# A change to a kernel

A Trainium2 kernel in raw Bass for eight cores. Each change is traced through the code before it is run; then its result is given, and at the end why.

## The inputs

From the reference program:

~~~python
kernel_name = 'mk_seq_preln_d1_jaxref_1024_73b811'
def setup_inputs(seed: int = 0):
    np.random.seed(seed)
    _w = jnp.asarray
    def _L0_attn_setup():
        import jax, jax.numpy as jnp
        import numpy as np
        B, S, D = (2, 2048, 1024)
        H, DH = (16, 64)
        WINDOW = 128
        key = jax.random.key(seed)
        k1, k2, k3 = jax.random.split(key, 3)
        x = jax.random.normal(k1, (B, S, D), dtype=jnp.float32)
        w_qkv = jax.random.normal(k2, (D, 3 * D), dtype=jnp.float32) * (1.0 / np.sqrt(D))
        w_out = jax.random.normal(k3, (D, D), dtype=jnp.float32) * (1.0 / np.sqrt(D))
        return {'x': x, 'w_qkv': w_qkv, 'w_out': w_out}
    _L0_attn_in = _L0_attn_setup()
    def _L0_ffn_setup():
        import jax, jax.numpy as jnp
        import numpy as np
        QB = 127.0
        EPS = 1e-05
        def _ste(x, q):
            return x + jax.lax.stop_gradient(q - x)
        def bitlinear(x, W, b):
            w_scale = jnp.clip(jnp.mean(jnp.abs(W)), EPS, None)
            Wq = _ste(W, jnp.clip(jnp.round(W / w_scale), -1.0, 1.0) * w_scale)
            x_scale = jnp.clip(jnp.max(jnp.abs(x), axis=-1, keepdims=True), EPS, None)
            xq = _ste(x, jnp.clip(jnp.round(x * (QB / x_scale)), -QB - 1.0, QB) * (x_scale / QB))
            return jnp.einsum('bnd,hd->bnh', xq, Wq) + b
        key = jax.random.key(seed)
        k0, k1, k2 = jax.random.split(key, 3)
        B, N, D = (8, 4096, 1024)
        H = int(D * 4.0)
        x = jax.random.normal(k0, (B, N, D), dtype=jnp.float32)
        W1 = jax.random.normal(k1, (H, D), dtype=jnp.float32) * 0.02
        b1 = jnp.zeros((H,), dtype=jnp.float32)
        W2 = jax.random.normal(k2, (D, H), dtype=jnp.float32) * 0.02
        b2 = jnp.zeros((D,), dtype=jnp.float32)
        return {'x': x, 'W1': W1, 'b1': b1, 'W2': W2, 'b2': b2}
    _L0_ffn_in = _L0_ffn_setup()
    _d = {
        "L0_attn_x": _L0_attn_in["x"],
        "L0_attn_w_qkv": _L0_attn_in["w_qkv"],
        "L0_attn_w_out": _L0_attn_in["w_out"],
        "L0_ffn_W1": _L0_ffn_in["W1"],
        "L0_ffn_b1": _L0_ffn_in["b1"],
        "L0_ffn_W2": _L0_ffn_in["W2"],
        "L0_ffn_b2": _L0_ffn_in["b2"],
    }
    _x0 = _d["L0_attn_x"]
    _d["L0_attn_x"] = jax.random.normal(jax.random.fold_in(jax.random.key(seed), 1), (16, 2048, 1024), dtype=_x0.dtype)
    del _x0
    return _d
~~~

## The kernel

This version passes the check below. Parts that the changes do not touch are left out, as marked.

~~~python
import numpy as np
import ml_dtypes
from contextlib import ExitStack
import concourse.bass as bass
import concourse.mybir as mybir
from concourse.bass_utils import run_bass_kernel_spmd
F32 = mybir.dt.float32
# ... lines 8 to 13 stand in the diff
B, S, D = 16, 2048, 1024
NCORES = 8
SEQ_PC = B // NCORES
T = 128
TPS = S // T
DC = D // 128
HN, DH = 16, 64
HF = 4096
NEG = -1.0e9
RND = 1536.0
BIG = 3.0e38
_SB_BASE = 16640
_SB_TOP = 229376
# ... lines 27 to 32 left out
def _build(nt):
    ntok = nt * T
    nstep = 4 * nt
    nc = bass.Bass("TRN2", target_bir_lowering=False)
    x_d = nc.dram_tensor("xc", [ntok, D], F32, kind="ExternalInput").ap()
    wqkv_d = nc.dram_tensor("wqkv", [D, 3 * D], F32, kind="ExternalInput").ap()
    wout_d = nc.dram_tensor("wout", [D, D], F32, kind="ExternalInput").ap()
    w1_d = nc.dram_tensor("w1t", [D, HF], F32, kind="ExternalInput").ap()
    w2_d = nc.dram_tensor("w2t", [HF, D], F32, kind="ExternalInput").ap()
# ... lines 42 to 48 stand in the diff
    cur = [_SB_BASE]
    def sb(name, n, dt, at=None):
        o = cur[0] if at is None else at
        o = (o + 31) & ~31
        h = nc._state.alloc_sbuf_tensor_at(name, [128, n], dt, offset=o)
        if at is None:
# ... lines 55 to 64 stand in the diff
    rstd2 = sb("rstd2", nt, F32)
    rsum = sb("rsum", 2 * nt, F32)
    cells = [sb("cells0", 48, F32), sb("cells1", 48, F32)]
    lnc = [sb("lnc0", 18, F32), sb("lnc1", 18, F32)]
    fqc = [sb("fqc0", 8, F32), sb("fqc1", 8, F32)]
    fhc = [sb("fhc0", 8, F32), sb("fhc1", 8, F32)]
    absc = sb("absc", 64, F32)
    W0 = (cur[0] + 63) & ~63
    cur[0] = W0
# ... lines 74 to 80 left out
    A2 = cur[0]
    xr = [sb("xr%d" % i, D, F32) for i in range(5)]
    xln = sb("xln", D, BF16)
    xlnT = [sb("xlnT%d" % i, D, BF16) for i in range(2)]
# ... lines 85 to 87 left out
    msc = [sb("msc%d" % i, D, F32) for i in range(2)]
    probs = [sb("probs%d" % i, D, BF16) for i in range(2)]
    PT = [sb("PT%d" % i, D, BF16) for i in range(2)]
# ... lines 91 to 97 stand in the diff
    assert cur[0] <= _SB_TOP, cur[0]
# ... lines 99 to 119 stand in the diff
            return ctx.enter_context(nc.psum_tensor(name, [128, n], dt)).ap()
        sc = [ps("sc0", 512, F32), ps("sc1", 512, F32)]
# ... lines 122 to 128 stand in the diff
            s = _Sem(name)
            s.h = ctx.enter_context(nc.semaphore(name))
            SEMS.append(s)
            return s
# ... lines 133 to 142 stand in the diff
        d_xt = sem("dT")
        d_tq = [sem("dQ%d" % i) for i in range(4)]
        QUEUE = {"pe": [], "dve": [], "act": [], "pool": [], "sp": []}
        def op(q, fn, waits=(), sig=True):
            s = ESEM[q] if sig else None
            QUEUE[q].append(([w for w in waits if w is not None], fn, s, 1))
            if s is None:
                return None
            s.n += 1
            return (s, s.n)
        def dma(q, out, in_, s, waits=()):
            QUEUE[q].append((
                [w for w in waits if w is not None],
                lambda e: e.dma_start(out=out, in_=in_), s, 16))
            s.n += 16
            return (s, s.n)
        def dma_tr(out, in_, s, waits=()):
            o = out.rearrange("p (c k) -> p c k", c=8)
            QUEUE["sp"].append((
                [w for w in waits if w is not None],
                lambda e: e.dma_start_transpose(out=o, in_=in_), s, 16))
            s.n += 16
            return (s, s.n)
        def mm(out, lhsT, rhs, start, stop, waits=(), sig=False):
            return op("pe", lambda e: e.matmul(out=out, lhsT=lhsT, rhs=rhs,
                                               start=start, stop=stop),
                      waits, sig)
        def tr(out, in_, ident, waits=(), sig=False):
            return op("pe", lambda e: e.transpose(out=out, in_=in_,
                                                  identity=ident), waits, sig)
        def act(out, in_, func, waits=(), bias=None, scale=None, accum=None):
# ... lines 174 to 182 left out
        def ts(q, out, in0, s1, s2, op0, op1=None, waits=()):
            if op1 is None:
                return op(q, lambda e: e.tensor_scalar(
                    out=out, in0=in0, scalar1=s1, scalar2=None, op0=op0), waits)
            return op(q, lambda e: e.tensor_scalar(
                out=out, in0=in0, scalar1=s1, scalar2=s2, op0=op0, op1=op1),
                waits)
        def tt(q, out, in0, in1, o, waits=()):
            return op(q, lambda e: e.tensor_tensor(out=out, in0=in0, in1=in1,
                                                   op=o), waits)
        def stt(out, in0, s, in1, op0, op1, waits=(), accum=None):
# ... lines 194 to 197 left out
            return op("dve", lambda e: e.scalar_tensor_tensor(
                out=out, in0=in0, scalar=s, in1=in1, op0=op0, op1=op1,
                accum_out=accum), waits)
        def red(out, in_, o, waits=(), absv=False):
            return op("dve", lambda e: e.tensor_reduce(
                out=out, in_=in_, axis=AX.X, op=o, apply_absolute_value=absv),
                waits)
        def recip(out, in_, waits=()):
            return op("dve", lambda e: e.reciprocal(out=out, in_=in_), waits)
        def vcopy(out, in_, waits=()):
            return op("dve", lambda e: e.tensor_copy(out=out, in_=in_), waits)
        def memset(q, ap_, val):
            return op(q, lambda e: e.memset(ap_, val))
        tk = {}
        def tok(*key):
            return tk.get(key if len(key) > 1 else key[0])
        tfree = [None, None]
        tturn = [0]
        def tbank():
            i = tturn[0]
            tturn[0] = 1 - i
# ... lines 219 to 225 stand in the diff
            s = t % 5
            tk["x", t] = dma("sp", xr[s], x_d[t * T:(t + 1) * T, :], d_x[s],
                             [tok("spill", t - 5), tok("sq", t - 5)])
        load_x(0)
        dma("sp", identb, identb_d, d_const)
# ... lines 231 to 241 left out
        npc = len(pieces)
        piece_ld = {}
        def piece_load(i):
            src, dst, key = pieces[i]
            piece_ld[i] = dma("sp", wst[i % 16], src, d_wst[i % 16],
                              [tok("cast", i - 16)])
        def piece_cast(i):
            src, dst, key = pieces[i]
# ... lines 250 to 253 left out
            else:
                v = act(dst, wst[i % 16], AF.Copy, w)
                tk[key + ("a",)] = v
            tk["cast", i] = v
        for i in range(16):
            piece_load(i)
# ... lines 260 to 274 stand in the diff
            for h in range(2):
# ... lines 276 to 310 stand in the diff
            w = [tok("xlnT", t), ffree[half], tok("w", g, "v"),
                 tok("w", g, "a")]
            for pr in range(4):
                col = g * D + (half * 4 + pr) * 128
                for c in range(DC):
# ... lines 316 to 321 left out
        def qk_ev(t, g, half):
            if g == 0:
                dst = qT[t % 2][:, half * 512:(half + 1) * 512]
            else:
                o = (t % 3) * D + half * 512
                dst = kT[:, o:o + 512]
# ... lines 328 to 331 left out
        def v_pe(t, half):
# ... lines 333 to 341 left out
        def v_ev(t, half):
            ffree[half] = act(vh[t % 3][:, half * 512:(half + 1) * 512],
                              fb[half], AF.Copy,
                              [tok("V", t, half), tok("AV", 4 * (t - 2) + 3)])
            tk["vh", t, half] = ffree[half]
# ... lines 347 to 354 left out
        def s_pe(j):
# ... lines 356 to 359 left out
            for pp in range(2):
                pr = 2 * c + pp
                for o in range(2):
                    p = mm(sc[o][:, pp * 256:pp * 256 + n],
# ... lines 364 to 366 left out
                           sig=(pp == 1 and o == 1))
# ... lines 368 to 394 left out
        def ex(j, hh):
# ... lines 396 to 399 left out
            v = act(probs[j % 2][:, hh * 256:hh * 256 + n],
                    msc[j % 2][:, hh * 256:hh * 256 + n], AF.Exp,
                    [tok("ttr", j, hh), tok("T", j - 2), tok("rcp", t - 2, 1)],
                    bias=cl[:, col:col + 1], scale=-1.0,
                    accum=cl[:, 16 + col:17 + col])
            if hh == 3:
                tk["EXP", j] = v
        def t_pe(j):
# ... lines 408 to 414 stand in the diff
                    i = hh * 2 + k
                    p = tr(tb[b][:, i * 128:(i + 1) * 128],
                           probs[j % 2][:, i * 128:(i + 1) * 128], identb, w,
                           sig=(hh == 3 and k == nb - 1))
# ... lines 419 to 432 stand in the diff
                blocks = [t]
            elif t % 3 == 0:
# ... lines 435 to 440 left out
            for hh in range(4):
                h = 4 * c + hh
                for k, bt in enumerate(blocks):
                    i = hh * 2 + k
                    p = mm(av[:, h * 64:(h + 1) * 64],
# ... lines 446 to 448 left out
                           sig=(hh == 3 and k == len(blocks) - 1))
                    w = ()
            tk["AV", j] = p
        def norm(t, half):
# ... lines 453 to 457 left out
            r = cl[:, 32 + 8 * half:40 + 8 * half]
            tk["N", t, half] = tt(
                "dve",
                attn[:, half * 512:(half + 1) * 512].rearrange(
                    "p (h d) -> p h d", h=8),
# ... lines 463 to 483 stand in the diff
            for c in range(DC):
                o = c * D + half * 512
                p = mm(dst, attnT[:, c * 128:(c + 1) * 128], wout[:, o:o + 512],
                       c == 0, c == DC - 1, w if c == 0 else (),
                       sig=(c == DC - 1))
            tk["O", t, half] = p
        def resid(t, half, src):
            x = xr[t % 5][:, half * 512:(half + 1) * 512]
            v = stt(x, src, 1.0, x, ALU.mult, ALU.add,
                    [tok("O", t, half), tok("xln", t)],
                    accum=rsum[:, 2 * t + half:2 * t + half + 1])
            tk["R", t, half] = v
            return v
        def ln2_sum(t):
            a = tt("dve", rsum[:, 2 * t:2 * t + 1], rsum[:, 2 * t:2 * t + 1],
                   rsum[:, 2 * t + 1:2 * t + 2], ALU.add,
                   [tok("R", t, 0), tok("R", t, 1)])
            tk["nmean", t] = ts("dve", nmean[:, t:t + 1],
                                rsum[:, 2 * t:2 * t + 1], -1.0 / D, None,
                                ALU.mult, waits=[a])
        def ln2_sq(t):
            tk["sq", t] = act(junk, xr[t % 5], AF.Square,
                              [tok("R", t, 0), tok("R", t, 1),
                               tok("nmean", t)],
                              bias=nmean[:, t:t + 1],
                              accum=ssq[:, t:t + 1])
        def spill(t):
            tk["spill", t] = dma("pool", x1_d[t * T:(t + 1) * T, :], xr[t % 5],
                                 d_sp[t % 5],
                                 [tok("R", t, 0), tok("R", t, 1)])
        def ln2_rstd(t0, t1):
            a = act(rstd2[:, t0:t1], ssq[:, t0:t1], AF.Ln,
                    [tok("sq", t1 - 1), tok("konst")], scale=1.0 / D,
                    bias=c_eps)
            a = act(rstd2[:, t0:t1], rstd2[:, t0:t1], AF.Exp, [a], scale=-0.5)
            for t in range(t0, t1):
                tk["rstd2", t] = a
        tasks = [("a1", i) for i in range(32)]
# ... lines 522 to 524 left out
        tasks += [("q2", i) for i in range(32)]
        ntask = len(tasks)
        task_ld = {}
        def task_src(kind, i):
            if kind in ("a1", "q1"):
# ... lines 530 to 544 stand in the diff
            a = ts("dve", wsc[:, o:o + 1], tbf[b][:, 0:1], 1.0 / (HF * D), 1e-5,
                   ALU.mult, ALU.max, [p])
            tfree[b] = a
            ts("dve", wsc[:, o + 1:o + 2], wsc[:, o:o + 1], 0.5, None,
               ALU.mult, waits=[a])
            ts("dve", wsc[:, o + 2:o + 3], wsc[:, o:o + 1], -0.5, None,
# ... lines 551 to 564 stand in the diff
                    o = (i // 4) * HF + (i % 4) * D
# ... lines 566 to 594 stand in the diff
                    [tok("xc", t), tok("hb", t - 2, 7)], absv=True)
            a = ts("dve", c[:, 1:2], c[:, 0:1], rstd2[:, t:t + 1], 1e-5,
                   ALU.mult, ALU.max, [a, tok("rstd2", t)])
            r = recip(c[:, 2:3], c[:, 1:2], [a])
            r = ts("dve", c[:, 3:4], c[:, 2:3], rstd2[:, t:t + 1], 127.0,
                   ALU.mult, ALU.mult, [r])
# ... lines 601 to 633 stand in the diff
                fhc[t % 2][:, r:r + 1], hbuf[:, r * 1024:(r + 1) * 1024],
                ALU.max, [tok("gelu", t, 2 * r + 1), tok("out", t - 2)],
                absv=True)
        def fh(t):
            c = fhc[t % 2]
            a = red(c[:, 4:5], c[:, 0:4], ALU.max, [tok("hmax", t, 3)])
            a = ts("dve", c[:, 4:5], c[:, 4:5], 1e-5, None, ALU.max, waits=[a])
            r = recip(c[:, 5:6], c[:, 4:5], [a])
            tk["fh", t] = ts("dve", c[:, 6:7], c[:, 5:6], 127.0, None,
                             ALU.mult, waits=[r])
            tk["s2", t] = ts("dve", c[:, 7:8], c[:, 4:5], wsc[:, 8:9], None,
                             ALU.mult, waits=[a, tok("thr", 1)])
        def rnd(t, r):
# ... lines 647 to 653 stand in the diff
                                hq[:, r * 1024:(r + 1) * 1024], -RND, None,
                                ALU.add, waits=[tok("rnd", t, r)])
        def tq(t, r):
            tk["hqT", t, r] = dma_tr(hqT[:, r * 1024:(r + 1) * 1024],
                                     hqb[:, r * 1024:(r + 1) * 1024], d_tq[r],
                                     [tok("hq", t, r), tok("W2", t - 1)])
        def w2_pe(t, k0, k1):
            p = None
            for k in range(k0, k1):
# ... lines 663 to 667 left out
                for n in range(2):
                    p = mm(av[:, n * 512:(n + 1) * 512],
                           hqT[:, k * 128:(k + 1) * 128],
                           W2q[:, k * D + n * 512:k * D + (n + 1) * 512],
                           k == 0, k == 31, w, sig=(k == 31 and n == 1))
                    w = ()
            if k1 == 32:
                tk["W2", t] = p
        def out(t):
# ... lines 677 to 866 stand in the diff
            def body(eng):
                seen = {}
# ... lines 869 to 879 left out
        with nc.Block() as block:
# ... lines 881 to 884 left out
            block.sync(run("sp"))
    mybir.codegen_inst_isa_subclasses(nc)
# ... lines 887 to 899 stand in the diff
    x = np.ascontiguousarray(np.asarray(L0_attn_x, dtype=np.float32))
    wqkv = np.ascontiguousarray(np.asarray(L0_attn_w_qkv, dtype=np.float32))
    wout = np.ascontiguousarray(np.asarray(L0_attn_w_out, dtype=np.float32))
    w1t = np.ascontiguousarray(np.asarray(L0_ffn_W1, dtype=np.float32).T)
# ... lines 904 to 910 stand in the diff
    nc = _NC_CACHE[nt]
    in_maps = []
    for c in range(NCORES):
        xs = np.ascontiguousarray(
# ... lines 915 to 921 stand in the diff
    return np.concatenate(
        [r["y"].reshape(SEQ_PC, S, D) for r in res.results], axis=0)
~~~

## The check

Each version is built for the chip and then run in the instruction-level simulator with its race detector on. The run must end, and the outputs must be finite and agree with the reference within bounds. A version can fail by a data race, a semaphore race, a deadlock, NaN or inf, wrong values, a read of memory that it has not written, or a refusal by the build. The simulator fills memory that was never written with NaN and refuses most reads of bytes that still belong to an earlier tile.

## Change 1, to the kernel above

~~~diff
--- before.py
+++ after.py
@@ -8,6 +8,7 @@
 BF16 = mybir.dt.bfloat16
 F16 = mybir.dt.float16
 F8 = mybir.dt.float8e4
+U8 = mybir.dt.uint8
 AF = mybir.ActivationFunctionType
 ALU = mybir.AluOpType
 AX = mybir.AxisListType
@@ -42,7 +43,6 @@
     b1_d = nc.dram_tensor("b1", [HF], F32, kind="ExternalInput").ap()
     b2_d = nc.dram_tensor("b2", [D], F32, kind="ExternalInput").ap()
     identb_d = nc.dram_tensor("identb", [128, 128], BF16, kind="ExternalInput").ap()
-    identh_d = nc.dram_tensor("identh", [128, 128], F16, kind="ExternalInput").ap()
     masks_d = nc.dram_tensor("masks", [128, 384], F32, kind="ExternalInput").ap()
     y_d = nc.dram_tensor("y", [ntok, D], F32, kind="ExternalOutput").ap()
     x1_d = nc.dram_tensor("x1sp", [ntok, D], F32, kind="Internal").ap()
@@ -55,10 +55,9 @@
             cur[0] = o + n * mybir.dt.size(dt)
         return h.ap()
     identb = sb("identb", 128, BF16)
-    identh = sb("identh", 128, F16)
     masks = sb("masks", 384, F32)
     konst = sb("konst", 8, F32)
-    c_eps, c_rnd, c_nrnd = konst[:, 0:1], konst[:, 1:2], konst[:, 2:3]
+    c_eps, c_rnd = konst[:, 0:1], konst[:, 1:2]
     wsc = sb("wsc", 12, F32)
     nmean = sb("nmean", nt, F32)
     ssq = sb("ssq", nt, F32)
@@ -91,7 +90,9 @@
     attn = sb("attn", D, BF16)
     attnT = sb("attnT", D, BF16)
     stg = [sb("stg%d" % i, D, F32) for i in range(2)]
-    tern = sb("tern", D, BF16)
+    stg += [sb("stg%d" % i, D, F32, at=W0 + 48 * 1024 + (i - 2) * 4096)
+            for i in range(2, 6)]
+    tern = [sb("tern%d" % i, D, U8) for i in range(2)]
     junk = sb("junk", D, BF16)
     ones = sb("ones", 128, F32, at=cur[0])
     cur[0] += 512
@@ -99,21 +100,19 @@
     cur[0] = A0
     b1b = sb("b1b", HF, F32)
     b2b = sb("b2b", D, F32)
-    x1r = [sb("x1r%d" % i, D, F32) for i in range(4)]
-    xcb = [sb("xcb%d" % i, D, F32) for i in range(2)]
-    xq = sb("xq", D, F16)
-    xqT = sb("xqT", D, BF16)
+    hbuf = sb("hbuf", HF, F32)
+    hb = [sb("hb%d" % i, 512, F32) for i in range(4)]
     assert cur[0] <= A1, cur[0]
     cur[0] = A1
-    hbuf = sb("hbuf", HF, F32)
-    assert cur[0] <= A2
-    cur[0] = A2
-    hb = [sb("hb%d" % i, 512, F32) for i in range(4)]
     hq = sb("hq", HF, F16)
     hqT = sb("hqT", HF, BF16)
-    yb = [sb("yb%d" % i, D, F32) for i in range(2)]
-    assert cur[0] <= _SB_TOP
-    xqb = xq.bitcast(BF16)
+    assert cur[0] <= A2
+    x1r = [xr[2], xr[3], xr[4], xr[0]]
+    xcb = stg[0:2]
+    xq = xln.bitcast(F16)
+    xqT = xlnT[0]
+    yb = msc
+    xqb = xln
     hqb = hq.bitcast(BF16)
     with ExitStack() as ctx:
         def ps(name, n, dt):
@@ -122,7 +121,6 @@
         av = ps("av", 1024, F32)
         fb = [ps("f0", 512, F32), ps("f1", 512, F32)]
         tb = [ps("tA", 1024, BF16), ps("tB", 1024, BF16)]
-        tbh = [tb[0].bitcast(F16), tb[1].bitcast(F16)]
         tbf = [tb[0].bitcast(F32), tb[1].bitcast(F32)]
         SEMS = []
         def sem(name):
@@ -133,10 +131,12 @@
         ESEM = {"pe": sem("sP"), "dve": sem("sV"), "act": sem("sA"),
                 "pool": sem("sG")}
         d_const = sem("dC")
-        d_bias = sem("dB")
+        d_bias = [sem("dB%d" % i) for i in range(5)]
+        d_xlnT = [sem("dU%d" % i) for i in range(2)]
+        d_at = sem("dA")
         d_wst = [sem("dW%d" % i) for i in range(16)]
         d_x = [sem("dX%d" % i) for i in range(5)]
-        d_stg = [sem("dS%d" % i) for i in range(2)]
+        d_stg = [sem("dS%d" % i) for i in range(6)]
         d_sp = [sem("dP%d" % i) for i in range(5)]
         d_x1 = [sem("dL%d" % i) for i in range(4)]
         d_y = [sem("dY%d" % i) for i in range(2)]
@@ -219,7 +219,6 @@
             return i
         k1 = memset("pool", c_eps, 1e-5)
         k1 = memset("pool", c_rnd, RND)
-        k1 = memset("pool", c_nrnd, -RND)
         tk["konst"] = k1
         tk["ones"] = memset("pool", ones, 1.0)
         def load_x(t):
@@ -260,15 +259,13 @@
             if i == 1:
                 load_x(1)
             if i == 3:
-                dma("sp", identh, identh_d, d_const, [tk["cb"]])
-                tk["ch"] = (d_const, d_const.n)
-                dma("sp", masks, masks_d, d_const, [tk["ch"]])
+                dma("sp", masks, masks_d, d_const, [tk["cb"]])
                 tk["cm"] = (d_const, d_const.n)
             if i == 7:
                 load_x(2)
             if i == 11:
                 load_x(3)
-        def ln1(t):
+        def ln1_stats(t):
             x = xr[t % 5]
             c = lnc[t % 2]
             a = None
@@ -276,35 +273,28 @@
                 a = op("dve", lambda e, o=c[:, 6 * h:6 * h + 6],
                        i=x[:, h * 512:(h + 1) * 512]: e.bn_stats(out=o, in_=i),
                        [tok("x", t), tok("xln", t - 2), tok("ln", t - 2)])
-            a = op("dve", lambda e: e.bn_aggr(out=c[:, 12:14], in_=c[:, 0:12]),
-                   [a])
-            b = act(c[:, 14:15], c[:, 13:14], AF.Ln, [a, tok("konst")],
-                    bias=c_eps)
-            b = act(c[:, 15:16], c[:, 14:15], AF.Exp, [b], scale=-0.5)
-            tk["ln", t] = b
-            v = op("dve", lambda e: e.scalar_tensor_tensor(
+            tk["mv", t] = op("dve", lambda e: e.bn_aggr(
+                out=c[:, 12:14], in_=c[:, 0:12]), [a])
+        def ln1_rstd(t):
+            c = lnc[t % 2]
+            b = act(c[:, 14:15], c[:, 13:14], AF.Ln,
+                    [tok("mv", t), tok("konst")], bias=c_eps)
+            tk["ln", t] = act(c[:, 15:16], c[:, 14:15], AF.Exp, [b],
+                              scale=-0.5)
+        def ln1_nmr(t):
+            c = lnc[t % 2]
+            tk["nmr", t] = op("dve", lambda e: e.scalar_tensor_tensor(
                 out=c[:, 16:17], in0=c[:, 12:13], scalar=-1.0,
-                in1=c[:, 15:16], op0=ALU.mult, op1=ALU.mult), [b])
-            tk["nmr", t] = v
+                in1=c[:, 15:16], op0=ALU.mult, op1=ALU.mult), [tok("ln", t)])
         def xln_(t):
             c = lnc[t % 2]
             tk["xln", t] = ts("pool", xln, xr[t % 5], c[:, 15:16], c[:, 16:17],
                               ALU.mult, ALU.add,
                               [tok("nmr", t), tok("ln", t), tok("x", t),
-                               tok("X", t - 1)])
-        def x_pe(t):
-            b = tbank()
-            for c in range(DC):
-                p = tr(tb[b][:, c * 128:(c + 1) * 128],
-                       xln[:, c * 128:(c + 1) * 128], identb,
-                       [tok("xln", t), tfree[b], tok("cb")] if c == 0 else (),
-                       sig=(c == DC - 1))
-            tk["X", t] = p
-            tk["xb", t] = b
-        def x_ev(t):
-            b = tk["xb", t]
-            tk["xlnT", t] = tfree[b] = act(
-                xlnT[t % 2], tb[b], AF.Copy, [tok("X", t), tok("V", t - 2, 1)])
+                               tok("xlnT", t - 1)])
+        def x_tr(t):
+            tk["xlnT", t] = dma_tr(xlnT[t % 2], xln, d_xlnT[t % 2],
+                                   [tok("xln", t), tok("V", t - 2, 1)])
         ffree = [None, None]
         def qk_pe(t, g, half):
             p = None
@@ -408,7 +398,7 @@
             t = j // 4
             nb = 1 if t % TPS == 0 else 2
             b = tbank()
-            w = [tok("EXP", j), tfree[b]]
+            w = [tok("EXP", j), tfree[b], tok("cb")]
             p = None
             for hh in range(4):
                 for k in range(nb):
@@ -419,14 +409,16 @@
                     w = ()
             tk["T", j] = p
             tk["tbk", j] = b
-        def pt_ev(j):
+        def pt_ev(j, on_act=False):
             b = tk["tbk", j]
             if (j // 4) % TPS == 0:
                 o = PT[j % 2].rearrange("p (h n) -> p h n", h=4)[:, :, 0:128]
                 i = tb[b].rearrange("p (h n) -> p h n", h=4)[:, :, 0:128]
             else:
                 o, i = PT[j % 2], tb[b]
-            tk["PT", j] = tfree[b] = vcopy(o, i, [tok("T", j), tok("AV", j - 2)])
+            w = [tok("T", j), tok("AV", j - 2)]
+            tk["PT", j] = tfree[b] = (act(o, i, AF.Copy, w) if on_act
+                                      else vcopy(o, i, w))
         def av_pe(j):
             t, c = j // 4, j % 4
             if t % TPS == 0:
@@ -463,21 +455,11 @@
                 av[:, half * 512:(half + 1) * 512].rearrange(
                     "p (h d) -> p h d", h=8),
                 r.unsqueeze(2).to_broadcast([128, 8, 64]), ALU.mult,
-                [a, tok("AV", 4 * t + 2 * half + 1), tok("AT", t - 1)])
-        def at_pe(t):
-            b = tbank()
-            p = None
-            for c in range(DC):
-                p = tr(tb[b][:, c * 128:(c + 1) * 128],
-                       attn[:, c * 128:(c + 1) * 128], identb,
-                       [tok("N", t, 0), tok("N", t, 1), tfree[b]]
-                       if c == 0 else (), sig=(c == DC - 1))
-            tk["AT", t] = p
-            tk["ab", t] = b
-        def at_ev(t):
-            b = tk["ab", t]
-            tk["attnT", t] = tfree[b] = act(
-                attnT, tb[b], AF.Copy, [tok("AT", t), tok("O", t - 1, 1)])
+                [a, tok("AV", 4 * t + 2 * half + 1), tok("attnT", t - 1)])
+        def at_tr(t):
+            tk["attnT", t] = dma_tr(attnT, attn, d_at,
+                                    [tok("N", t, 0), tok("N", t, 1),
+                                     tok("O", t - 1, 1)])
         def o_pe(t, half, dst, free):
             w = [tok("attnT", t), free, tok("w", 3, "v"), tok("w", 3, "a")]
             p = None
@@ -530,15 +512,23 @@
                 return w1_d[(i // 4) * 128:(i // 4 + 1) * 128,
                             (i % 4) * D:(i % 4 + 1) * D]
             return w2_d[i * 128:(i + 1) * 128, :]
+        def slot(n):
+            return n % 6 if n < 96 else n % 2
+        last_user = {}
+        prior = {}
+        for n in range(ntask):
+            prior[n] = last_user.get(slot(n))
+            last_user[slot(n)] = n
         def task_load(n):
-            if n < ntask:
-                kind, i = tasks[n]
-                task_ld[n] = dma("sp", stg[n % 2], task_src(kind, i),
-                                 d_stg[n % 2], [tok("task", n - 2)])
+            kind, i = tasks[n]
+            k = slot(n)
+            task_ld[n] = dma("sp", stg[k], task_src(kind, i), d_stg[k],
+                             [tok("task", prior[n]), tok("w", 3, "a"),
+                              tok("w", 3, "v")])
         def scale_pe(g):
             b = tbank()
             v = red(wsc[:, 10 + g:11 + g], absc[:, 32 * g:32 * g + 32],
-                    ALU.add, [tok("abs", g)])
+                    ALU.add, [tok("absa", g), tok("absv", g)])
             p = mm(tbf[b][:, 0:1], ones, wsc[:, 10 + g:11 + g], True, True,
                    [v, tfree[b], tok("ones")], sig=True)
             o = 5 * g
@@ -551,14 +541,25 @@
                ALU.mult, waits=[a])
             tk["thr", g] = ts("dve", wsc[:, o + 3:o + 4], wsc[:, o:o + 1],
                               1.0 / 127.0, None, ALU.mult, waits=[a])
+        def task_pool(n):
+            kind, i = tasks[n]
+            g = 0 if kind[1] == "1" else 1
+            tk["tern", n] = ts("pool", tern[n % 2], stg[slot(n)],
+                               wsc[:, 5 * g + 2:5 * g + 3], None, ALU.is_lt,
+                               waits=[task_ld[n], tok("thr", g),
+                                      tok("ternq", n % 2)])
         def task_run(n):
             kind, i = tasks[n]
-            s = stg[n % 2]
+            s = stg[slot(n)]
             g = 0 if kind[1] == "1" else 1
             if kind[0] == "a":
-                v = act(s, s, AF.Abs, [task_ld[n]],
-                        accum=absc[:, 32 * g + i:32 * g + i + 1])
-                tk["abs", g] = v
+                a = absc[:, 32 * g + i:32 * g + i + 1]
+                if n < 32 and n % 2 == 0:
+                    v = red(a, s, ALU.add, [task_ld[n]], absv=True)
+                    tk["absv", g] = v
+                else:
+                    v = act(s, s, AF.Abs, [task_ld[n]], accum=a)
+                    tk["absa", g] = v
                 tk["task", n] = v
             else:
                 if g == 0:
@@ -566,29 +567,38 @@
                     dst = W1q[:, o:o + D]
                 else:
                     dst = W2q[:, i * D:(i + 1) * D]
-                a = ts("dve", tern, s, wsc[:, 5 * g + 2:5 * g + 3], None,
-                       ALU.is_lt, waits=[task_ld[n], tok("thr", g),
-                                         tok("tern")])
                 v = op("dve", lambda e, th=wsc[:, 5 * g + 1:5 * g + 2]:
                        e.scalar_tensor_tensor(
-                           out=dst, in0=s, scalar=th, in1=tern, op0=ALU.is_gt,
-                           op1=ALU.subtract, saturate=False),
-                       [a, tok("w", 3, "a"), tok("w", 3, "v")])
-                tk["tern"] = v
+                           out=dst, in0=s, scalar=th, in1=tern[n % 2],
+                           op0=ALU.is_gt, op1=ALU.subtract, saturate=False),
+                       [tok("tern", n), tok("w", 3, "a"), tok("w", 3, "v")]
+                       + [tok("task", k) for k in range(90, 96) if g == 1])
+                tk["ternq", n % 2] = v
                 tk["task", n] = v
                 tk["wq", g] = v
-            task_load(n + 2)
-        def load_x1(t, waits=()):
+        def load_x1(t):
             s = t % 4
             tk["x1", t] = dma("sp", x1r[s], x1_d[t * T:(t + 1) * T, :], d_x1[s],
-                              [tok("spill", t), tok("out", t - 4)] + list(waits))
-        def front_pool(t):
+                              [tok("spill", t), tok("out", t - 4)] +
+                              ([tok("spill", nt - 5 + t),
+                                tok("sq", nt - 5 + t)] if t < 4 else []))
+        def load_bias(i):
+            if i < 4:
+                tk["b1", i] = dma("sp", b1b[:, i * D:(i + 1) * D],
+                                  b1_d[i * D:(i + 1) * D].partition_broadcast(
+                                      128), d_bias[i], [tok("V", nt - 1, 1)])
+            else:
+                tk["b2"] = dma("sp", b2b, b2_d.partition_broadcast(128),
+                               d_bias[4], [tok("V", nt - 1, 1)])
+        def front_pool(t, waits=()):
+            tk["xc", t] = ts("pool", xcb[t % 2], x1r[t % 4], nmean[:, t:t + 1],
+                             None, ALU.add,
+                             waits=[tok("x1", t), tok("nmean", t),
+                                    tok("xq", t - 2)] + list(waits))
+        def add_bias(t):
             x = x1r[t % 4]
-            a = ts("pool", xcb[t % 2], x, nmean[:, t:t + 1], None, ALU.add,
-                   waits=[tok("x1", t), tok("nmean", t), tok("xq", t - 2)])
-            tk["xc", t] = a
             tk["xbias", t] = tt("pool", x, x, b2b, ALU.add,
-                                [tok("bias"), a])
+                                [tok("b2"), tok("xc", t)])
         def front_dve(t):
             c = fqc[t % 2]
             a = red(c[:, 0:1], xcb[t % 2], ALU.max,
@@ -601,33 +611,40 @@
             tk["dq", t] = ts("dve", c[:, 4:5], c[:, 1:2], wsc[:, 3:4], None,
                              ALU.mult, waits=[a, tok("thr", 0)])
             a = ts("dve", xq, xcb[t % 2], c[:, 3:4], RND,
-                   ALU.mult, ALU.add, [r, tok("xqT", t - 1)])
+                   ALU.mult, ALU.add,
+                   [r, tok("xqT", t - 1) if t else tok("xlnT", nt - 1)])
             tk["xq", t] = ts("dve", xqb, xq, -RND, None, ALU.add, waits=[a])
         def xt(t):
             tk["xqT", t] = dma_tr(xqT, xqb, d_xt,
-                                  [tok("xq", t), tok("W1", t - 1, 7)])
+                                  [tok("xq", t), tok("W1", t - 1, 7),
+                                   tok("V", nt - 2, 1)])
         ub = [sc[0], sc[1], fb[0], fb[1]]
         ufree = [None] * 4
+        def ubank(t, u):
+            return (2, 3, 2, 3, 2, 3, 0, 1)[u] if t == 0 else u % 4
         def w1_pe(t, u):
-            w = [tok("xqT", t), ufree[u % 4], tok("wq", 0)]
+            b = ubank(t, u)
+            w = [tok("xqT", t), ufree[b], tok("wq", 0)]
             p = None
             for c in range(DC):
                 o = c * HF + u * 512
-                p = mm(ub[u % 4], xqT[:, c * 128:(c + 1) * 128],
+                p = mm(ub[b], xqT[:, c * 128:(c + 1) * 128],
                        W1q[:, o:o + 512], c == 0, c == DC - 1,
                        w if c == 0 else (), sig=(c == DC - 1))
             tk["W1", t, u] = p
         def pre_gelu(t, u):
             c = fqc[t % 2]
-            tk["hb", t, u] = ufree[u % 4] = stt(
-                hb[u % 4], ub[u % 4], c[:, 4:5], b1b[:, u * 512:(u + 1) * 512],
+            b = ubank(t, u)
+            tk["hb", t, u] = ufree[b] = stt(
+                hb[u % 4], ub[b], c[:, 4:5], b1b[:, u * 512:(u + 1) * 512],
                 ALU.mult, ALU.add,
-                [tok("W1", t, u), tok("dq", t), tok("bias"),
+                [tok("W1", t, u), tok("dq", t), tok("b1", u // 2),
+                 tok("V", nt - 1, 1),
                  tok("gelu", t, u - 4) if u >= 4 else tok("gelu", t - 1, u + 4)])
         def gelu(t, u):
             tk["gelu", t, u] = act(
                 hbuf[:, u * 512:(u + 1) * 512], hb[u % 4], AF.Gelu,
-                [tok("hb", t, u), tok("hmax", t - 1, u // 2),
+                [tok("hb", t, u), tok("V", nt - 1, 1), tok("hmax", t - 1, u // 2),
                  tok("rnd", t - 1, u // 2)])
         def hmax(t, r):
             tk["hmax", t, r] = red(
@@ -647,7 +664,7 @@
             tk["rnd", t, r] = act(
                 hq[:, r * 1024:(r + 1) * 1024],
                 hbuf[:, r * 1024:(r + 1) * 1024], AF.Identity,
-                [tok("fh", t), tok("hqT", t - 1, r)],
+                [tok("fh", t), tok("hqT", t - 1, r), tok("O", nt - 1, 1)],
                 bias=c_rnd, scale=fhc[t % 2][:, 6:7])
         def unoff(t, r):
             tk["hq", t, r] = ts("dve", hqb[:, r * 1024:(r + 1) * 1024],
@@ -677,190 +694,241 @@
             tk["out", t] = stt(yb[t % 2], av, fhc[t % 2][:, 7:8], x1r[t % 4],
                                ALU.mult, ALU.add,
                                [tok("W2", t), tok("s2", t), tok("xbias", t),
-                                tok("y", t - 2)])
+                                tok("y", t - 2), tok("EXP", nstep - 1)])
             tk["y", t] = dma("sp", y_d[t * T:(t + 1) * T, :], yb[t % 2],
                              d_y[t % 2], [tok("out", t)])
-        ln1(0)
+        ln1_stats(0)
+        ln1_rstd(0)
+        ln1_nmr(0)
         xln_(0)
+        x_tr(0)
         for i in range(8):
             piece_cast(i)
-        x_pe(0)
-        x_ev(0)
-        ln1(1)
-        for i in range(16, npc):
-            piece_load(i) if i < 24 else None
-            if i - 8 < 16:
-                piece_cast(i - 8)
-        qk_pe(0, 0, 0)
-        qk_ev(0, 0, 0)
-        qk_pe(0, 0, 1)
-        qk_ev(0, 0, 1)
+        ln1_stats(1)
+        ln1_rstd(1)
+        ln1_nmr(1)
         xln_(1)
-        qk_pe(0, 1, 0)
-        qk_ev(0, 1, 0)
-        qk_pe(0, 1, 1)
-        qk_ev(0, 1, 1)
+        x_tr(1)
+        for i in range(16, 24):
+            piece_load(i)
+        for i in range(8, 16):
+            piece_cast(i)
+        for g in range(2):
+            for h in range(2):
+                qk_pe(0, g, h)
+                qk_ev(0, g, h)
         for i in range(24, npc):
             piece_load(i)
         for i in range(16, 24):
             piece_cast(i)
         s_pe(0)
         ttr(0)
-        v_pe(0, 0)
-        v_ev(0, 0)
-        v_pe(0, 1)
-        v_ev(0, 1)
-        x_pe(1)
-        x_ev(1)
-        ln1(2)
-        xln_(2)
+        for h in range(2):
+            v_pe(0, h)
+            v_ev(0, h)
+        ln1_stats(2)
         for hh in range(4):
             ex(0, hh)
         load_x(4)
-        task_load(0)
-        task_load(1)
         for i in range(24, npc):
             piece_cast(i)
-        tn = [0]
-        def unit(t, c, h):
-            if c == 0 and t + 1 < nt:
-                return (lambda: qk_pe(t + 1, 0, h)), (lambda: qk_ev(t + 1, 0, h))
-            if c == 1 and t + 1 < nt:
-                return (lambda: qk_pe(t + 1, 1, h)), (lambda: qk_ev(t + 1, 1, h))
+        at_step = [[] for _ in range(nstep)]
+        n = 0
+        for j in range(1, nstep):
+            k = 1
+            if j < 40 and j % 3 == 0:
+                k = 2
+            elif 40 <= j < 80 and j % 8 == 5:
+                k = 2
+            for _ in range(k):
+                if n < ntask:
+                    at_step[j].append(n)
+                    n += 1
+        assert n == ntask
+        assert max(j for j in range(nstep) if at_step[j]) <= nstep - 10
+        to_load = list(range(ntask))
+        for n in range(6):
+            task_load(to_load.pop(0))
+        def fill(t, c, h):
+            last = t + 1 == nt
             if c == 2 and t >= 1:
                 def res():
                     ffree[h] = resid(t - 1, h, fb[h])
                 return (lambda: o_pe(t - 1, h, fb[h], ffree[h])), res
-            if c == 3 and t + 1 < nt:
+            if c == 2:
+                return None, None
+            if not last:
+                if c < 2:
+                    return ((lambda: qk_pe(t + 1, c, h)),
+                            (lambda: qk_ev(t + 1, c, h)))
                 return (lambda: v_pe(t + 1, h)), (lambda: v_ev(t + 1, h))
-            return None, None
+            u = {0: 0, 1: 2, 3: 4}[c] + h
+            def mms():
+                ufree[2 + h] = ffree[h]
+                w1_pe(0, u)
+            def ev():
+                if u < 4:
+                    pre_gelu(0, u)
+                    ffree[h] = ufree[2 + h]
+            return mms, ev
         prev_ev = None
         for j in range(nstep):
             t, c = j // 4, j % 4
-            f1, e1 = unit(t, c, 0)
-            f2, e2 = unit(t, c, 1)
+            f1, e1 = fill(t, c, 0)
+            f2, e2 = fill(t, c, 1)
             nxt = j + 1 < nstep
+            mine = at_step[j]
+            late = t == nt - 1
+            if j >= 1:
+                for _ in at_step[j - 1]:
+                    if to_load:
+                        task_load(to_load.pop(0))
+            for n in mine:
+                if n == 32:
+                    scale_pe(0)
+                if n == 96:
+                    scale_pe(1)
+                if tasks[n][0][0] == "q":
+                    task_pool(n)
+            if c == 1 and 2 <= t and t + 3 < nt:
+                load_x(t + 3)
             if nxt:
                 s_pe(j + 1)
                 ttr(j + 1)
             if prev_ev is not None:
                 prev_ev()
-            if c == 0 and t >= 1:
-                pass
-            if c == 1 and t >= 1:
-                at_pe(t - 1)
-                at_ev(t - 1)
-            if c == 2 and t + 2 < nt and t >= 1:
-                x_pe(t + 2)
-                x_ev(t + 2)
-            elif c == 2 and t == 0:
-                x_pe(2)
-                x_ev(2)
             if nxt:
                 ex(j + 1, 0)
                 ex(j + 1, 1)
             if f1 is not None:
                 f1()
-                e1()
-            if tn[0] < ntask and j >= 1:
-                kind, i = tasks[tn[0]]
-                if kind == "q1" and i == 0:
-                    scale_pe(0)
-                if kind == "q2" and i == 0:
-                    scale_pe(1)
-                task_run(tn[0])
-                tn[0] += 1
+                e1() if c != 2 and not late else None
+            for n in mine:
+                if tasks[n][0][0] == "a":
+                    task_run(n)
+            if c == 1:
+                for n in mine:
+                    if tasks[n][0][0] == "q":
+                        task_run(n)
             if nxt:
                 ex(j + 1, 2)
                 ex(j + 1, 3)
             if j >= 1:
                 av_pe(j - 1)
-                if c == 0:
-                    norm(t - 1, 1)
-                if c == 2:
-                    norm(t, 0)
+            if c == 0 and t >= 1:
+                norm(t - 1, 1)
+                at_tr(t - 1)
+            if c == 2 and f1 is not None:
+                e1()
+            if c == 2:
+                norm(t, 0)
             t_pe(j)
-            pt_ev(j)
+            pt_ev(j, on_act=(c == 3 and any(n >= 96 for n in mine)))
+            if late and c != 2:
+                e1()
             if f2 is not None:
                 f2()
             prev_ev = e2
-            if c == 3 and t >= 1:
-                ln2_sum(t - 1)
-                ln2_sq(t - 1)
-                spill(t - 1)
-                if t + 4 < nt:
-                    load_x(t + 4)
+            if c != 1:
+                for n in mine:
+                    if tasks[n][0][0] == "q":
+                        task_run(n)
+            if c == 0:
+                if t >= 2:
+                    ln2_sum(t - 2)
+                    ln2_sq(t - 2)
+                if t + 2 < nt:
+                    ln1_rstd(t + 2)
+                    ln1_nmr(t + 2)
+                    xln_(t + 2)
+                    x_tr(t + 2)
+                if t >= 2:
+                    spill(t - 2)
             if c == 3 and t + 3 < nt:
-                ln1(t + 3)
-                xln_(t + 3)
-        if prev_ev is not None:
-            prev_ev()
-        while tn[0] < ntask:
-            task_run(tn[0])
-            tn[0] += 1
+                ln1_stats(t + 3)
+            if t == nt - 2:
+                if c == 0:
+                    load_x1(0)
+                if c == 1:
+                    ln2_rstd(0, nt - 4)
+                    load_x1(1)
+                    front_pool(0, [tok("task", n) for n in
+                                   range(ntask - 2, ntask)])
+                if c == 2:
+                    front_dve(0)
+                    front_pool(1)
+                if c == 3:
+                    xt(0)
+                    for i in range(5):
+                        load_bias(i)
+            if late:
+                if c == 0:
+                    load_x1(2)
+                    front_dve(1)
+                if c == 2:
+                    for u in range(4):
+                        gelu(0, u)
+        ufree[0] = ufree[1] = tok("TTR", nstep - 1)
         lt = nt - 1
         av_pe(nstep - 1)
+        for u in (4, 5):
+            pre_gelu(0, u)
         norm(lt, 1)
-        at_pe(lt)
-        at_ev(lt)
+        at_tr(lt)
+        xt(1)
+        for u in (6, 7):
+            w1_pe(0, u)
+            pre_gelu(0, u)
+        hmax(0, 0)
+        hmax(0, 1)
+        for u in range(4, 8):
+            gelu(0, u)
         for h in range(2):
-            o_pe(lt, h, fb[h], ffree[h])
-            ffree[h] = resid(lt, h, fb[h])
-        ln2_sum(lt)
-        ln2_sq(lt)
-        spill(lt)
-        ln2_rstd(0, nt)
-        done_a = [tok("O", lt, 1), tok("R", lt, 1), tok("sq", lt),
-                  tok("task", ntask - 1)]
-        dma("sp", b1b, b1_d.partition_broadcast(128), d_bias, done_a)
-        dma("sp", b2b, b2_d.partition_broadcast(128), d_bias,
-            [(d_bias, 16)])
-        tk["bias"] = (d_bias, d_bias.n)
-        for t in range(4):
-            load_x1(t, done_a if t == 0 else ())
-        for u in range(4):
-            ufree[u] = None
-        ufree[0] = ufree[1] = tok("TTR", nstep - 1)
-        ufree[2], ufree[3] = ffree
-        op("act", lambda e: e.activation(out=hq[:, 0:1], in_=c_eps,
-                                         func=AF.Copy),
-           [tok("spill", t) for t in range(nt - 5, nt)] + done_a)
-        op("dve", lambda e: e.tensor_copy(out=yb[0][:, 0:1], in_=c_eps),
-           [tok("spill", t) for t in range(nt - 5, nt)] + done_a)
-        for t in range(2):
-            front_pool(t)
-        front_dve(0)
-        tk["out", -1] = tok("N", lt, 1)
-        xt(0)
-        front_dve(1)
-        for it in range(-1, nt):
-            w1t = it + 1
-            if it >= 0:
-                for r in range(4):
-                    tq(it, r)
+            o_pe(lt, h, av[:, h * 512:(h + 1) * 512], tok("N", lt, 1))
+            resid(lt, h, av[:, h * 512:(h + 1) * 512])
+        hmax(0, 2)
+        hmax(0, 3)
+        fh(0)
+        for r in range(4):
+            rnd(0, r)
+            unoff(0, r)
+        for t in (lt - 1, lt):
+            ln2_sum(t)
+            ln2_sq(t)
+            spill(t)
+        tk["out", -1] = tok("R", lt, 1)
+        for t in range(3):
+            add_bias(t)
+        front_pool(2)
+        front_dve(2)
+        for it in range(nt):
+            for r in range(4):
+                tq(it, r)
             if it >= 1:
                 out(it - 1)
-                if it + 3 < nt:
-                    load_x1(it + 3)
-            if w1t < nt:
+            if it + 3 < nt:
+                load_x1(it + 3)
+            if it + 1 < nt:
                 for u in range(8):
-                    w1_pe(w1t, u)
-                    pre_gelu(w1t, u)
-                    gelu(w1t, u)
+                    w1_pe(it + 1, u)
+                    pre_gelu(it + 1, u)
+                    gelu(it + 1, u)
                     if u % 2 == 1 and u >= 3:
-                        hmax(w1t, u // 2 - 1)
-                hmax(w1t, 3)
-                fh(w1t)
+                        hmax(it + 1, u // 2 - 1)
+                hmax(it + 1, 3)
+                fh(it + 1)
                 for r in range(4):
-                    rnd(w1t, r)
-                    unoff(w1t, r)
+                    rnd(it + 1, r)
+                    unoff(it + 1, r)
+            if it == 1:
+                ln2_rstd(nt - 4, nt)
             if it + 2 < nt:
                 xt(it + 2)
                 if it + 3 < nt:
                     front_pool(it + 3)
+                    add_bias(it + 3)
                     front_dve(it + 3)
-            if it >= 0:
-                w2_pe(it, 0, 32)
+            w2_pe(it, 0, 32)
         out(nt - 1)
         QUEUE["sp"].append(([tok("y", nt - 2), tok("y", nt - 1)], None, None, 0))
         def run(q):
@@ -887,13 +955,12 @@
     return nc
 def _consts():
     identb = np.eye(128, dtype=ml_dtypes.bfloat16)
-    identh = np.eye(128, dtype=np.float16)
     a = np.arange(128)[:, None]
     b = np.arange(128)[None, :]
     m_prev = np.where(b > a, 0.0, NEG).astype(np.float32)
     m_cur = np.where(b <= a, 0.0, NEG).astype(np.float32)
     masks = np.concatenate([m_prev, m_cur, m_prev], axis=1)
-    return identb, identh, np.ascontiguousarray(masks)
+    return identb, np.ascontiguousarray(masks)
 _NC_CACHE = {}
 def kernel(L0_attn_x, L0_attn_w_qkv, L0_attn_w_out, L0_ffn_W1, L0_ffn_b1,
            L0_ffn_W2, L0_ffn_b2):
@@ -904,7 +971,7 @@
     w2t = np.ascontiguousarray(np.asarray(L0_ffn_W2, dtype=np.float32).T)
     b1 = np.ascontiguousarray(np.asarray(L0_ffn_b1, dtype=np.float32))
     b2 = np.ascontiguousarray(np.asarray(L0_ffn_b2, dtype=np.float32))
-    identb, identh, masks = _consts()
+    identb, masks = _consts()
     nt = SEQ_PC * TPS
     if nt not in _NC_CACHE:
         _NC_CACHE[nt] = _build(nt)
@@ -915,7 +982,7 @@
             x[c * SEQ_PC:(c + 1) * SEQ_PC].reshape(SEQ_PC * S, D))
         in_maps.append({
             "xc": xs, "wqkv": wqkv, "wout": wout, "w1t": w1t, "w2t": w2t,
-            "b1": b1, "b2": b2, "identb": identb, "identh": identh,
+            "b1": b1, "b2": b2, "identb": identb,
             "masks": masks,
         })
     res = run_bass_kernel_spmd(nc, in_maps, core_ids=list(range(NCORES)))
~~~

### Trace

1. The diff, in order.
   - Adds `U8`. Drops `identh` and `c_nrnd`.
   - `stg` grows to six slots, with slots 2..5 at `W0 + 48 * 1024`. `tern` becomes two U8 buffers.
   - Phase B buffers move: `hbuf` and `hb` after `b2b`, `hq` and `hqT` at A1. `x1r`, `xcb`, `xq`, `xqT`, `yb` become aliases of `xr`, `stg`, `xln`, `xlnT[0]`, `msc`.
   - New semaphores: five `d_bias`, two `d_xlnT`, `d_at`, six `d_stg`.
   - `ln1` is split in three. PE transposes of `xln` and `attn` become DMA transposes. `pt_ev` may run on ScalarE.
   - `slot`, `prior`, `task_load`, `task_pool` and `task_run` are new or rewritten. `load_x1`, `load_bias`, `front_pool`, `add_bias` and `ubank` are changed.
   - The schedule is rewritten around `at_step`, `to_load` and `fill`.

2. Space of the aliases. A0..A1 held 16+4+16+8+2+2 = 48 KiB of phase B buffers. It now holds `b1b` 16, `b2b` 4, `hbuf` 16, `hb` 8 = 44 KiB. A1..A2 held `hbuf`, 16 KiB. It now holds `hq` 8 plus `hqT` 8 = 16 KiB. Both fit. The exact contents of the W0 region are in omitted lines.

3. Does `load_x1` overwrite live rows of `xr`? Loads 0..3 go to `xr[2], xr[3], xr[4], xr[0]`, last held by t = 27, 28, 29, 30. The waits are `tok("spill", nt - 5 + t)` and the matching `sq`, also 27..30. `spill(27)` is traced at t=29, c=0; `spill(28)` at t=30, c=0; `spill(29)` at t=31, c=0, just before `load_x1(2)` in the same step. The tokens exist, so this closes.

4. Normal x loads: `load_x(t + 3)` at c=1 for t=2 loads 5 and waits for `spill(0)`, traced at t=2, c=0. At t=28 it loads 31. Closed.

5. DMA transposes. `x_tr(t)` writes `xlnT[t % 2]` after `tok("V", t - 2, 1)`, and `xln_` waits for `xlnT` of t-1, so the writes of `xln` follow its reads. `at_tr(t)` waits for both `N` and `O` of t-1, and `norm` waits for `attnT` of t-1. All are issued by SP, so there is one transpose stream, and the Trainium skill's rule on DMA transposes about two streams (DMA: Bandwidth & Descriptors) is not touched. bf16 is a 2-byte dtype.

6. Early W1 units in the last tile. Units 0..5 use banks 2, 3, i.e. `fb[h]`. At c=0, `ffree[h]` is the `v_ev(31, h)` token; h=1 is set through `prev_ev` at the step's start. At c=1, units 2 and 3 follow `pre_gelu` 0 and 1. At c=2, `o_pe(30, h)` waits on `pre_gelu` 2 and 3. At c=3, units 4 and 5 wait on `resid`. Units 6 and 7 take `sc` banks after `TTR`. Closed.

7. Task counts per step. For j=1..39 there are 39+13 = 52 tasks. For 40..79 there are 40+5 = 45 (the doubles are 45, 53, 61, 69, 77), total 97. The remaining 31 end at j=110, which is at most 118. Cumulative: through 24, 32; through 74, 91; through 76, 93; through 77, 95; through 78, 96; through 79, 97. So task 32 runs at step 25, task 96 at step 79, and neither shares a step with the preceding scale input. `scale_pe` sees its `abs` tokens.

8. Does `scale_pe` wait on both engines? For g=0, even tasks are on VectorE (`absv`) and odd ones on ScalarE (`absa`); it waits for both. For g=1 all are on ScalarE and `absv` is None. Closed.

9. Slots of loads with n<96: `n % 6`, `prior[n] = n - 6`. Six loads are issued up front (0..5); each step then issues as many as the previous step ran tasks. At the start of step j, the loads traced are 6 + cum(j-1). Load 6 is traced at step 2, after task 0 was traced in step 1. In general load n is traced only once task n-6 is. The token exists and the wait is real.

10. Slots with n>=96: `return n % 6 if n < 96 else n % 2`. `prior[96]` = 90 and `prior[97]` = 91, both traced in time. `prior[98]` is the last user of slot 0, which is task 96. When is load 98 traced? It needs 99 loads, cum(j-1) = 93, so j=77. Task 96 is traced at j=79. Is `tok("task", 96)` available at j=77? `tok` returns `tk.get(...)`, evaluated when `task_load` is called, so it yields None, and `dma` filters with `if w is not None`. No wait for task 96 is attached to load 98.

11. Can the other waits of load 98 order it? Its remaining list is `tok("w", 3, "a")` and `tok("w", 3, "v")`, finished long before. SP reaches it after load 97, which waits for task 91, and after transposes of step 76, whose producers precede task 96. `task_pool(96)` reads `stg[slot(96)]` = `stg[0]` only after `scale_pe(1)`, which follows task 95 at step 78. So no chain leads from task 96's readers (Pool `is_lt`, then the VectorE `scalar_tensor_tensor`) to load 98.

12. Is load 96 itself ordered before load 98? Load 96 is traced at step 75 (cum(74) = 91), also into `stg[0]`, on `d_stg[0]`. Nothing on SP waits for its completion. The Trainium skill's DMA page states that two DMAs through the same engine are not ordered and only the completion semaphore orders them. The two writes of `stg[0]` are therefore unordered too.

13. The pattern continues: loads 99 and 100 are traced at step 78, with priors 97 and 98 not yet traced; load 102 at step 80, prior 100. Every load from 98 to 127 loses its wait, because it is traced six tasks ahead while the ring has two slots. Task 96 would most likely quantize rows of a later W2 block, giving wrong `W2q`.

14. The semaphore side: the wait of task 96 on `d_stg[0]` can be met in part by increments of load 98, since both can be in flight. That is a second fault from the same cause, and it accompanies the memory conflict.

15. Remaining places. q2 writes into `W2q` wait for tasks 90..95, which release the upper `stg` slots. `xcb = stg[0:2]` is guarded by tasks 126 and 127. `ternq` is traced a step or more before its reuse of the same parity. `hq` waits for `O` of 31. Nothing earlier in time was found.

16. Weighing: the missing wait on loads 98 and later holds on every schedule. Its first form is a DMA write to `stg[0]` unordered with the previous DMA write and with the Pool read of task 96. The semaphore race has the same origin, and wrong values would follow if neither detector stopped the run. The forecast is a data race on `stg[0]`, met around step 77 of the attention loop.

Verdict before the run: it fails with a data race (chance of passing: 4 in 100).

### Result

The version failed with a data race.

~~~text
RaceCondition: Single-core race (core 0)
WRITE(stg0_102) without proper synchronization with prior op WRITE(stg0_102) that updates dS0 to 272, but this WRITE only waited on dS0 >= 256. Both are SDMA packets (numbered per (queue, engine) ring, over the whole run, in the order their producers registered them): prior is packets on HWDGE queue of SP (qSPDynamicHW) engines 0,1,2,3,4,5,6,7,8,9,10,11,12,13,14,15 (#191 on engine 0); current is packets on HWDGE queue of SP (qSPDynamicHW) engines 0,1,2,3,4,5,6,7,8,9,10,11,12,13,14,15 (#195 on engine 0): same ring (engine 0), but no packet from #191 up to (not including) #195 carries DMB or WB, [cut]
Prior Instruction I-20266 :  SP DMACopy out=[dt.float32@stg0_102_set:[[1024, 128], [1, 1024]]] in=[dt.float32@w2t_set:[[1024, 128], [1, 1024]]] queue=qSPDynamicHW mode=Copy oob_is_err=True cce_op=AluOpType.bypass single_packet=False ant_dge_precooked=True  update:S[dS0]+=16
Current Instruction I-20275 :  SP DMACopy out=[dt.float32@stg0_102_set:[[1024, 128], [1, 1024]]] in=[dt.float32@w2t_set+262144:[[1024, 128], [1, 1024]]] queue=qSPDynamicHW mode=Copy oob_is_err=True cce_op=AluOpType.bypass single_packet=False ant_dge_precooked=True  update:S[dS0]+=16
~~~

## Trying a fix

Step 10 found it: I-20266 is load 96 (dS0 to 272), I-20275 load 98, and 256 is load 90's count. Loading must await task 96's token. The same early lookup leaves `xt(1)` without `W1` 0,7 and `add_bias(2)` without `xc` 2; both are reordered.

~~~diff
--- before.py
+++ after.py
@@ -781,7 +781,6 @@
             late = t == nt - 1
             if j >= 1:
-                for _ in at_step[j - 1]:
-                    if to_load:
-                        task_load(to_load.pop(0))
+                while to_load and tok("task", prior[to_load[0]]):
+                    task_load(to_load.pop(0))
             for n in mine:
                 if n == 32:
@@ -876,8 +875,8 @@
         norm(lt, 1)
         at_tr(lt)
-        xt(1)
         for u in (6, 7):
             w1_pe(0, u)
             pre_gelu(0, u)
+        xt(1)
         hmax(0, 0)
         hmax(0, 1)
@@ -898,7 +897,7 @@
             spill(t)
         tk["out", -1] = tok("R", lt, 1)
+        front_pool(2)
         for t in range(3):
             add_bias(t)
-        front_pool(2)
         front_dve(2)
         for it in range(nt):
~~~

Loads below 98 keep their steps. Load 98 moves to step 80, after task 96 at step 79, and task 98 runs at step 81, so every load still precedes its task. All added waits name earlier-traced work, so no cycle arises. The two reordered tail calls now find their tokens. The remaining risk is a fault in left-out lines or the mixed U8 operands. Chance of passing: 80 in 100.

The patched version failed with a data race.

~~~text
RaceCondition: Single-core race (core 0)
WRITE(junk_110) without proper synchronization with prior op WRITE(junk_110) which is Activation instruction #885, but this WRITE is only synchronized with Activation instructions through #884.
Prior Instruction I-18433 : ACT Activation out=[dt.bfloat16@junk_110_set:[[1024, 128], [1, 1024]], dt.float32@ssq_48_set+30:[[32, 128], [1, 1]]] in=[dt.float32@xr0_80_set:[[1024, 128], [1, 1024]], dt.float32@nmean_47_set+30:[[32, 128], [1, 1]], 1, 0] func=ActivationFunctionType.Square  update:S[sA]++1
Current Instruction I-18435 : ACT Activation out=[dt.bfloat16@junk_110_set:[[1024, 128], [1, 1024]], dt.float32@ssq_48_set+31:[[32, 128], [1, 1]]] in=[dt.float32@xr1_81_set:[[1024, 128], [1, 1024]], dt.float32@nmean_47_set+31:[[32, 128], [1, 1]], 1, 0] func=ActivationFunctionType.Square  update:S[sA]++1
~~~

### A second try, on top of the first

The first fault is gone: the `stg0` race no longer appears, and another one that it hid now shows. The message names two `Square` activations with `ssq` columns 30 and 31: `ln2_sq(30)`, #885, and `ln2_sq(31)`. Both write all of `junk`. The second waits for `R` and `nmean` of 31; VectorE reaches that `nmean` after `unoff(0, 3)`, which waited for `rnd(0, 3)`, the ScalarE operation traced just before `ln2_sq(30)`. That agrees with "through #884": queue order alone does not count. The change's line `for t in (lt - 1, lt):` set it off by tracing the two calls with no ScalarE operation between; earlier calls lay a tile apart. A repair can supply a wait for the previous `sq`. Put in `ln2_sq`, it covers every pair.

~~~diff
--- before.py
+++ after.py
@@ -487,5 +487,5 @@
             tk["sq", t] = act(junk, xr[t % 5], AF.Square,
                               [tok("R", t, 0), tok("R", t, 1),
-                               tok("nmean", t)],
+                               tok("nmean", t), tok("sq", t - 1)],
                               bias=nmean[:, t:t + 1],
                               accum=ssq[:, t:t + 1])
~~~

The token of `ln2_sq(30)` is traced before `ln2_sq(31)`, so both writes of `junk` are ordered and no cycle arises. In the second phase, same-engine reuse of `hb`, `hbuf`, `hq`, `xcb`, `fqc` and `fhc` is already held by a token that follows the earlier use. Left-out lines, such as the waits of `w2_pe`, and wrong values from the rest of the change remain the risk. Chance of passing: 83 in 100.

The patched version passed the check.

The run confirms the three edits of the first try and the wait on `sq` together, and the fault is cured; the patched version was not run on a chip. The reorderings of `xt(1)` and `front_pool(2)` were not tested alone. From load 98 on, the load-ahead shrinks from six tasks to the two buffers, and the transpose `xt(1)` now waits for the last two W1 units, which read the `xqT` that it overwrites. The wait on the previous `sq` is one repair of the second race, not the only one: a second scratch buffer for alternate tiles would also part the two writes, though it was not run. No other place to mend shows.

## Why change 1 failed

Two DMAs on one ring are unordered in their writes without a completion wait: the message and the Trainium skill's DMA page say so. Before, `task_load(n + 2)` stood after `tk["task", n]` was set.

In the second run the detector asks for a wait even between two ScalarE writes of the same bytes. Before, `at_ev(lt)` on ScalarE lay between the last two `Square` operations, and `R` of `lt` followed it.

A chip could be harmed by the first fault: `stg0` can be overwritten before task 96's Pool and Vector reads, giving wrong `W2q` (not run). The second race is another matter: no printed line reads `junk`, so by the printed code the order of its two writes changes no result, and the wait on `sq` serves the check.

The trace in hindsight. The forecast was right, by the true cause: steps 10 to 12 decided it. The counts 52, 91, 93, 95, 96 and 97 recount correctly.

The semaphore fault of step 14 is absent from the patched version, because load 98 waits there for task 96, which waited for load 96.

Three later hazards went unnoticed. `xt(1)` and `add_bias(2)` looked up tokens that did not exist yet; both were mended before any run could report them. Step 15 says only that nothing earlier in time was found, which holds; the second run stopped at a later place, the back-to-back `ln2_sq` calls. Step 2 notes that the W0 contents are left out; nothing in the finding rests on them.

To carry over. When a change deepens prefetch and looks up waits in a token table as it traces, check for each load, above all where the ring shrinks, that the previous slot user's token already exists at that call, since a missing one silently drops the wait. Where a new schedule brings two operations of one engine together, check their shared scratch as well.
